# A change to a kernel

A Trainium2 kernel in raw Bass. Each change is traced through the code before it is run; then its result is given, and at the end why.

## The inputs

From the reference program:

~~~python
kernel_name = 'mk_seq_preln_d1_jaxref_r8_dc0886'
_drawn_inputs = setup_inputs
def setup_inputs(seed: int=0):
    np.random.seed(seed)
    _w = jnp.asarray
    def _L0_attn_setup():
        import jax, jax.numpy as jnp
        import numpy as np
        B, L, D = (2, 256, 128)
        H, HD = (16, 64)
        LD = 32
        key = jax.random.key(seed)
        ks = jax.random.split(key, 6)
        s = lambda fan_in: 1.0 / np.sqrt(fan_in)
        x_bld = jax.random.normal(ks[0], (B, L, D), dtype=jnp.float32)
        Wq = jax.random.normal(ks[1], (D, H, HD), dtype=jnp.float32) * s(D)
        Wkv_down = jax.random.normal(ks[2], (D, LD), dtype=jnp.float32) * s(D)
        Wk_up = jax.random.normal(ks[3], (LD, H, HD), dtype=jnp.float32) * s(LD)
        Wv_up = jax.random.normal(ks[4], (LD, H, HD), dtype=jnp.float32) * s(LD)
        Wout = jax.random.normal(ks[5], (H, HD, D), dtype=jnp.float32) * s(H * HD)
        return {'x_bld': x_bld, 'Wq': Wq, 'Wkv_down': Wkv_down, 'Wk_up': Wk_up, 'Wv_up': Wv_up, 'Wout': Wout}
    _L0_attn_in = _L0_attn_setup()
    def _L0_ffn_setup():
        import jax, jax.numpy as jnp
        import numpy as np
        TEMPERATURE = 0.5
        CAPACITY_FACTOR = 1.25
        TOP_K = 1
        key = jax.random.key(seed)
        ks = jax.random.split(key, 5)
        B, S, D, H, E = (4, 256, 128, 256, 8)
        s = 0.02
        return {'x': jax.random.normal(ks[0], (B, S, D), jnp.float32), 'gate_w': jax.random.normal(ks[1], (E, D), jnp.float32) * s, 'gate_b': jnp.zeros((E,), jnp.float32), 'rms_w': jnp.ones((E,), jnp.float32), 'w1': jax.random.normal(ks[2], (E, D, H), jnp.float32) * s, 'b1': jnp.zeros((E, H), jnp.float32), 'w2': jax.random.normal(ks[3], (E, H, D), jnp.float32) * s, 'b2': jnp.zeros((E, D), jnp.float32)}
    _L0_ffn_in = _L0_ffn_setup()
    _d = {'L0_attn_x_bld': _L0_attn_in['x_bld'], 'L0_attn_Wq': _L0_attn_in['Wq'], 'L0_attn_Wkv_down': _L0_attn_in['Wkv_down'], 'L0_attn_Wk_up': _L0_attn_in['Wk_up'], 'L0_attn_Wv_up': _L0_attn_in['Wv_up'], 'L0_attn_Wout': _L0_attn_in['Wout'], 'L0_ffn_gate_w': _L0_ffn_in['gate_w'], 'L0_ffn_gate_b': _L0_ffn_in['gate_b'], 'L0_ffn_rms_w': _L0_ffn_in['rms_w'], 'L0_ffn_w1': _L0_ffn_in['w1'], 'L0_ffn_b1': _L0_ffn_in['b1'], 'L0_ffn_w2': _L0_ffn_in['w2'], 'L0_ffn_b2': _L0_ffn_in['b2']}
    _x0 = _d['L0_attn_x_bld']
    _d['L0_attn_x_bld'] = jax.random.normal(jax.random.fold_in(jax.random.key(seed), 1), (32, 256, 128), dtype=_x0.dtype)
    del _x0
    return _d
def setup_inputs(seed=0):
    import zlib
    import numpy as np
    out = dict(_drawn_inputs(seed))
    spreads = {'L0_ffn_gate_b': (0.0, 0.1),
     'L0_ffn_rms_w': (1.0, 0.2),
     'L0_ffn_b1': (0.0, 0.1),
     'L0_ffn_b2': (0.0, 0.1)}
    factors = {}
    for name, (base, spread) in spreads.items():
        noise = np.random.default_rng([zlib.crc32(name.encode()), seed]).standard_normal(out[name].shape)
        drawn = base * np.exp(spread * noise) if base else spread * noise
        out[name] = jnp.asarray(drawn.astype(out[name].dtype))
    for name, factor in factors.items():
        out[name] = (out[name] * factor).astype(out[name].dtype)
    return out
~~~

## The kernel

This version passes the check below. Parts that the changes do not touch are left out, as marked.

~~~python
import concourse.bass as bass
from concourse import mybir
from contextlib import ExitStack
def preln_block(nc, x, Wq, Wkv, Wk_up, Wv_up, Wout, gate_w, gate_b, rms_w, w1, b1, w2, b2, out):
    F32, F32R, BF16 = mybir.dt.float32, mybir.dt.float32r, mybir.dt.bfloat16
    ALU, ACT, AX = mybir.AluOpType, mybir.ActivationFunctionType, mybir.AxisListType
    B, L, D = x.shape
    _, H, HD = Wq.shape
    C = Wkv.shape[1]
    E, _, FH = w1.shape
    P = 128
    G = P // C
    NG = H // G
    QT = L // P
    NT = B * QT
    NBUF = 3
    PR = 6
    HC = E * FH // P
    CH = 512
    CT = CH // P
    NC = NT // CT
    SQ = NT // 4
    EPS = 1e-5
    MASKED = -1.0e30
    KS = 3 * C
    PG = G * L + G * P
# ... lines 27 to 30 left out
    with keep:
        def sem(name):
            return keep.enter_context(nc.semaphore(name))
        def sb(name, shape, dt=F32, ctx=keep):
            return ctx.enter_context(nc.sbuf_tensor(name, shape, dt))
        X = sb("X", [P, NT, D])
# ... lines 37 to 40 left out
        ident = sb("ident", [P, P])
        w1_raw = sb("w1_raw", [P, E, FH])
        w2_sb = sb("w2_sb", [P, HC, D])
        banks = [keep.enter_context(nc.psum_tensor(f"bank{i}", [P, 512], F32)) for i in range(2)]
        SA = keep.enter_context(nc.psum_tensor("scores_q", [P, 3, 512], F32))
        SB_ = keep.enter_context(nc.psum_tensor("scores_k", [P, 3, 512], F32))
        with ExitStack() as a:
# ... lines 48 to 58 left out
            O = sb("O", [P, NG, L], F32, a)
# ... lines 60 to 69 left out
            A = sb("A", [P, H, C], F32, a)
# ... lines 71 to 100 left out
            def later(b, k):
                return not isinstance(b, int) or b >= k
            def turn(r, u, k):
                return r + (u + k) // NBUF, (u + k) % NBUF
            with nc.Block() as block:
                @block.sync
                def _(sp):
                    sp.dma_start(wq_sb, Wq.rearrange("d h k -> d (h k)")).then_inc(wq_in, 16)
                    sp.dma_start(wk_sb, Wk_up.rearrange("c h k -> c (h k)")).then_inc(wk_in, 16)
                    sp.dma_start(wv_sb, Wv_up.rearrange("c h k -> c (h k)")).then_inc(wk_in, 16)
                    sp.dma_start(X[:, 0:16, :], x_tiles[:, 0:16, :]).then_inc(x_in[0], 16)
                    sp.dma_start(wo_sb, Wout.rearrange("(g a) k o -> (a k) g o", a=2)).then_inc(wo_in, 16)
                    for n in range(1, 4):
                        sp.dma_start(X[:, 16 * n:16 * n + 16, :], x_tiles[:, 16 * n:16 * n + 16, :]).then_inc(x_in[n], 16)
                    sp.dma_start(w1_raw[:, :, :], w1.rearrange("e d f -> d e f")).then_inc(ffn_in, 16)
                    sp.dma_start(w2_sb[:, :, :], w2.rearrange("e (a p) d -> p (e a) d", p=P)).then_inc(ffn_in, 16)
                    def stack_q(b, r, u):
                        sp.wait_ge(q_lo_done, 2 * b + 2)
                        for j in range(G):
                            for k, src in enumerate((q_hi, q_lo, q_hi)):
                                sp.dma_start(Qs[u][k * C:(k + 1) * C, j::G, :].bitcast(F32),
                                             src[j * C:(j + 1) * C, :, :].bitcast(F32)).then_inc(q_stacked[u], 16)
                    def stack_m(b, r, u):
                        sp.wait_ge(m_done, b + 1)
                        for k, src in enumerate((m_hi, m_lo)):
                            sp.dma_start(Qs[u][KS + k:KS + k + 1, :, :].rearrange("o h (s q) -> o (h s) q", q=P).bitcast(F32),
                                         src[:, :].bitcast(F32)).then_inc(m_stacked[u], 16)
                    stack_q(0, 0, 0)
                    stack_q(1, 0, 1)
                    stack_m(0, 0, 0)
                    def step(i, r, u, ahead):
                        if ahead >= 2:
                            stack_q(i + 2, *turn(r, u, 2))
                        if ahead:
                            stack_m(i + 1, *turn(r, u, 1))
                    batches(sp, step)
                    sp.wait_ge(ffn_in, 32)
                @block.gpsimd
                def _(pool):
# ... lines 140 to 146 left out
                    def root(n):
                        pool.wait_ge(var_ready, n + 1)
                        pool.tensor_tensor(rstd[:, SQ * n:SQ * n + SQ], std[:, SQ * n:SQ * n + SQ], neg_half[:, :],
                                           ALU.pow).then_inc(rstd_done, 1)
                    pool.affine_select(out=mask[:, :, :], in_=mask[:, :, :], compare_op=ALU.is_ge, fill=MASKED, base=0,
                                       pattern=[[0, G], [-1, P]], channel_multiplier=1).then_inc(consts, 1)
                    W = C // NG
# ... lines 154 to 169 left out
                    def sum_probs(b, t, u):
                        blocks = Pr[(NG * u + t) % PR][:, :].rearrange("p (n q) -> p n q", q=P)
                        pool.wait_ge(masked, NG * b + t + 1)
                        pool.tensor_tensor(blocks[:, 3 * G:4 * G, :], blocks[:, 1:2 * G:2, :], blocks[:, 2 * G:3 * G, :],
                                           ALU.add).then_inc(summed, 1)
# ... lines 175 to 180 left out
                    def step(i, r, u, ahead):
                        mask_probs(i, 0, u)
                        sum_probs(i, 0, u)
                        mask_probs(i, 1, u)
                        if later(i, 1):
                            divide(i - 1)
                        mask_probs(i, 2, u)
                        sum_probs(i, 1, u)
                        sum_probs(i, 2, u)
                        mask_probs(i, 3, u)
                        sum_probs(i, 3, u)
                        if isinstance(i, int) and i + 1 < 4:
                            root(i + 1)
# ... lines 194 to 212 left out
                    def copy_xT(b):
                        act.wait_ge(xT_ready, b + 1)
                        act.activation(xnT[:, :], banks[0][:, 0:L], ACT.Copy).then_inc(xT_copied, 1)
                    def high_latents(b, u):
                        act.wait_ge(lat_ready, b + 1)
                        act.activation(Ls[u][0:KS, :], banks[0][0:KS, 0:L], ACT.Copy)
                        act.activation(Ln[u][:, :, :].rearrange("p s c -> p (s c)"), banks[0][:, L:L + QT * C],
                                       ACT.Copy).then_inc(lat_hi_done, 1)
# ... lines 221 to 227 left out
                    def copy_o(b, t):
                        act.wait_ge(o_ready, NG * b + t + 1)
                        if later(b, 1):
                            act.wait_ge(on_done, b)
                        act.activation(O[:, t, :], banks[int(t != 1)][:, 0:L], ACT.Copy).then_inc(o_copied, 1)
# ... lines 233 to 245 left out
                    def step(i, r, u, ahead):
                        if ahead >= 2:
                            copy_xT(i + 2)
                        exps(i, 0, u)
                        if ahead >= 2:
                            high_latents(i + 2, (u + 2) % NBUF)
                        exps(i, 1, u)
                        if ahead >= 2:
                            high_queries(i + 2, turn(r, u, 1))
                        exps(i, 2, u)
                        copy_o(i, 0)
                        copy_o(i, 1)
                        exps(i, 3, u)
                        copy_o(i, 2)
                        copy_o(i, 3)
                    batches(act, step)
                @block.vector
                def _(dve):
# ... lines 264 to 278 left out
                    def normalize(b):
                        if later(b, 1):
                            dve.wait_ge(xT_ready, b)
                        for s in range(QT):
                            n = bass.ds(b * QT + s, 1)
                            ins = dve.tensor_scalar(xn[:, s, :], X[:, n, :].rearrange("p o d -> p (o d)"),
                                                    mv[:, n, 0:1].rearrange("p o d -> p (o d)"), rstd[:, n],
                                                    ALU.subtract, ALU.mult)
                        ins.then_inc(xn_ready, 1)
                    def low_latents(b, u):
                        dve.wait_ge(lat_hi_done, b + 1)
                        dve.tensor_tensor(Ls[u][2 * C:KS, :], banks[0][2 * C:KS, 0:L], Ls[u][2 * C:KS, :].bitcast(F32),
                                          ALU.subtract).then_inc(lat_lo_done, 1)
                    def low_queries(b):
                        for k in range(2):
                            dve.wait_ge(q_hi_done, 2 * b + k + 1)
                            dve.tensor_tensor(q_lo[:, 2 * k:2 * k + 2, :].rearrange("p t q -> p (t q)"), banks[1 - k][:, :],
                                              q_hi[:, 2 * k:2 * k + 2, :].rearrange("p t q -> p (t q)").bitcast(F32),
                                              ALU.subtract).then_inc(q_lo_done, 1)
                    def maxima(b, t):
                        dve.wait_ge(scores_ready, NG * b + t + 1)
# ... lines 300 to 303 left out
                        dve.tensor_reduce(nmax[:, G * t:G * t + G, 1], SA[:, 1:3, :].rearrange("p a (j k) -> p (a j) k", k=L),
                                          axis=AX.X, op=ALU.max, negate=True).then_inc(max_done, 1)
                    def split_max(b, r, u):
                        dve.wait_ge(mT_ready, b + 1)
                        if later(b, 1):
                            rr, uu = turn(r, u, -1)
                            dve.wait_ge(m_stacked[uu], 32 * (rr + 1))
                        dve.tensor_copy(m_hi[:, :], banks[1][0:H * QT, 0:P]).then_inc(mhi_done, 1)
                        dve.wait_ge(mhi_done, b + 1)
                        dve.tensor_tensor(m_lo[:, :], banks[1][0:H * QT, 0:P], m_hi[:, :].bitcast(F32), ALU.subtract).then_inc(m_done, 1)
                    def invert_sums(b):
                        dve.wait_ge(d_ready, b + 1)
                        if later(b, 1):
                            dve.wait_ge(rdb_done, b)
                        dve.reciprocal(rden[:, :], banks[0][:, 0:L]).then_inc(rden_done, 1)
                    def spread_sums(b):
                        dve.wait_ge(rden_done, b + 1)
# ... lines 321 to 326 left out
                    def residual(b):
                        dve.wait_ge(out_ready, b + 1)
                        xb = X[:, bass.ds(b * QT, QT), :]
                        dve.tensor_tensor(xb, banks[0][:, 0:L].rearrange("p (s d) -> p s d", d=D), xb, ALU.add).then_inc(x1_done, 1)
                    token_stats(0)
                    dve.wait_ge(rstd_done, 1)
# ... lines 333 to 341 left out
                    def step(i, r, u, ahead):
                        if later(i, 1):
                            invert_sums(i - 1)
                        for t in range(NG):
                            if ahead:
                                maxima(i + 1, t)
                            if t == 0 and later(i, 1):
                                spread_sums(i - 1)
                            if t == 0 and ahead >= 2:
                                low_latents(i + 2, (u + 2) % NBUF)
                            if t == 1 and ahead >= 2:
                                low_queries(i + 2)
                            if t == 2 and ahead >= 3:
                                if later(i, NBUF):
                                    dve.wait_ge(rstd_done, 4)
                                normalize(i + 3)
                        if later(i, 1):
                            residual(i - 1)
                        if ahead:
                            split_max(i + 1, *turn(r, u, 1))
                        if isinstance(i, int) and i + 1 < 4:
                            token_stats(i + 1)
# ... lines 364 to 368 left out
                def _(pe):
# ... lines 370 to 395 left out
                    def transpose_x(b):
                        pe.wait_ge(xn_ready, b + 1)
                        for s in range(QT):
                            ins = pe.transpose(banks[0][:, s * P:s * P + P], xn[:, s, :], ident[:, :])
                        ins.then_inc(xT_ready, 1)
# ... lines 401 to 425 left out
                    def scores_T(b, t, u):
                        K = KS + 2
# ... lines 428 to 431 left out
                        pe.matmul(SB_[:, 2, :], Ls[u][0:K, P:L], Qs[u][0:K, G * t:G * t + G, P:L],
                                  start=True, stop=True).then_inc(scoresT_ready, 1)
                    def parts(u, t):
                        p = Pr[(4 * u + t) % PR]
                        for j in range(G):
                            yield 0, j, p[:, j * L:j * L + L], slice(0, L)
                        for j in range(G):
                            yield 1, j, p[:, G * L + j * P:G * L + j * P + P], slice(P, L)
                    def weigh(b, t, u, bank):
                        pe.wait_ge(masked, NG * b + t + 1)
                        for s, j, p, q in parts(u, t):
                            ins = pe.matmul(bank[C * j:C * j + C, q], Ln[u][:, s, :], p, start=(s == 0), stop=(s == 1),
                                            skip_group_check=True)
                        ins.then_inc(o_ready, 1)
                    def sums(b, u, bank, ts):
                        for t in ts:
                            pe.wait_ge(summed, NG * b + t + 1)
# ... lines 449 to 453 left out
                        if ts[-1] == NG - 1:
                            ins.then_inc(d_ready, 1)
                    def project(b, bank):
                        pe.wait_ge(on_done, b + 1)
                        for s in range(QT):
                            for t in range(NG):
                                ins = pe.matmul(bank[:, s * D:s * D + D], On[:, t, s * P:s * P + P], Wvo[:, t, :],
                                                start=(t == 0), stop=(t == NG - 1))
                        ins.then_inc(out_ready, 1)
                    def transpose_max():
                        pe.transpose(banks[1][0:H * QT, 0:P], nmax[:, :, :].rearrange("p h s -> p (h s)"),
                                     ident[:, :]).then_inc(mT_ready, 1)
                    for b in range(2):
                        if b:
# ... lines 468 to 481 left out
                    def step(i, r, u, ahead):
                        r1, u1 = turn(r, u, 1)
                        for t in range(NG):
                            if ahead:
                                if t == 0:
                                    pe.wait_ge(q_stacked[u1], 16 * 3 * G * (r1 + 1))
                                pe.wait_ge(max_done, NG * (i + 1) + t)
                                scores(i + 1, t, u1)
                            if t == 0:
                                if later(i, 1):
                                    pe.wait_ge(rden_done, i)
                                if ahead >= 2:
                                    transpose_x(i + 2)
                                pe.wait_ge(m_stacked[u], 32 * (r + 1))
                            if t > 0 or later(i, 1):
                                pe.wait_ge(exp_done, NG * i + t)
                            scores_T(i, t, u)
                            if t == 0 and ahead >= 2:
                                latents(i + 2)
                            if t == 1 and ahead >= 2:
                                if later(i, 1):
                                    pe.wait_ge(o_copied, NG * i)
                                else:
                                    pe.wait_ge(m_done, 1)
                                queries(i + 2, 0)
                                pe.wait_ge(lat_lo_done, i + 3)
                                queries(i + 2, 1)
                            if t == 2:
                                if ahead >= 2:
                                    pe.wait_ge(q_lo_done, 2 * i + 5)
                                else:
                                    pe.wait_ge(o_copied, NG * i)
                                weigh(i, 0, u, banks[1])
                                if ahead >= 2:
                                    pe.wait_ge(q_lo_done, 2 * i + 6)
                                weigh(i, 1, u, banks[0])
                            if t == 3:
                                pe.wait_ge(o_copied, NG * i + 2)
                                if later(i, 1):
                                    project(i - 1, banks[0])
                                weigh(i, 2, u, banks[1])
                        if later(i, 1):
                            pe.wait_ge(x1_done, i)
                        sums(i, u, banks[0], range(2))
                        pe.wait_ge(o_copied, NG * i + 3)
                        if ahead:
                            pe.wait_ge(max_done, NG * (i + 2))
                            transpose_max()
                        sums(i, u, banks[0], range(2, NG))
                        if ahead:
                            pe.wait_ge(m_done, i + 2)
                        weigh(i, 3, u, banks[1])
                    batches(pe, step)
                    pe.wait_ge(rden_done, B)
                    project(B - 1, banks[0])
        with ExitStack() as f:
            NH, RU = 4, 2
            w1_hi = sb("w1_hi", [P, E, FH], F32R, f)
            w1_lo = sb("w1_lo", [P, E, FH], F32R, f)
            b1_rows = sb("b1_rows", [HC, P], F32, f)
            b1_col = sb("b1_col", [P, HC], F32, f)
            gw = sb("gw", [E, D], F32, f)
            gw_hi = sb("gw_hi", [P, E], F32R, f)
            gw_lo = sb("gw_lo", [P, E], F32R, f)
            rows = sb("rows", [1, 2, E], F32, f)
            b2_rows = sb("b2_rows", [E, D], F32, f)
            ones = sb("ones", [E, P], F32, f)
            gate_bc = sb("gate_bc", [P, 2, E], F32, f)
            b2_bc = sb("b2_bc", [P, D], F32, f)
            mv2 = [sb(f"mv2_{u}", [P, CT, 2], F32, f) for u in range(2)]
            var_eps = sb("var_eps", [P, CT], F32, f)
            rstd2 = [sb(f"rstd2_{u}", [P, CT], F32, f) for u in range(2)]
# ... lines 554 to 556 left out
            x_hi = [sb(f"x_hi{u}", [P, CH], F32R, f) for u in range(2)]
            x_lo = [sb(f"x_lo{u}", [P, CH], F32R, f) for u in range(2)]
            hid = [sb(f"hid{k}", [P, CH], F32, f) for k in range(NH)]
            lg = sb("lg", [P, CT, E], F32, f)
            lg2 = sb("lg2", [P, CT, E], F32, f)
            ms = sb("ms", [P, CT], F32, f)
            rms = sb("rms", [P, CT], F32, f)
# ... lines 564 to 566 left out
            g = sb("g", [P, CT], F32, f)
            norm = [sb(f"norm{u}", [P, CT], F32, f) for u in range(2)]
            y = [sb(f"y{u}", [P, CT, D], F32, f) for u in range(2)]
            bank_xT, bank_lg = SB_[:, 0, :], SB_[:, 1, :]
            b1_in, b1_done, gw_in, b2_in, f_consts = sem("b1_in"), sem("b1_done"), sem("gw_in"), sem("b2_in"), sem("f_consts")
            gwT_ready, w1h_done, w_done, gwh_done, bc_ready, bc_done = [sem(n_) for n_ in
                ("gwT_ready", "w1h_done", "w_done", "gwh_done", "bc_ready", "bc_done")]
# ... lines 574 to 577 left out
                ("var_done", "rstd2_done", "xn2_done", "xT2_ready", "xhi_done", "xlo_done")]
            lg_ready, ms_done, rms_done, z_done, ez_done, norm_done = [sem(n_) for n_ in
                ("lg_ready", "ms_done", "rms_done", "z_done", "ez_done", "norm_done")]
            up_ready, hid_done, down_done, gate_step, bias_added, y_done = [sem(n_) for n_ in
                ("up_ready", "hid_done", "down_done", "gate_step", "bias_added", "y_done")]
            stored = [sem(f"stored{u}") for u in range(2)]
            def chunks(eng, step):
                for c in range(2):
                    step(c, 0, c, True)
                with eng.Fori(1, NC // 2 - 1) as r:
                    for u in range(2):
                        step(2 * r + u, r, u, True)
                for c in range(NC - 2, NC):
                    step(c, c // 2, c % 2, c + 1 < NC)
            def after(c, k):
                return not isinstance(c, int) or c >= k
            with nc.Block() as block:
                @block.sync
                def _(sp):
                    sp.dma_start(gw[:, :], gate_w).then_inc(gw_in, 16)
                    sp.dma_start(rows[:, 0, :], gate_b.rearrange("(o e) -> o e", o=1)).then_inc(gw_in, 16)
                    sp.dma_start(rows[:, 1, :], rms_w.rearrange("(o e) -> o e", o=1)).then_inc(gw_in, 16)
                    sp.dma_start(b2_rows[:, :], b2).then_inc(b2_in, 16)
                    sp.dma_start(b1_rows[:, :], b1.rearrange("e (a p) -> (e a) p", p=P)).then_inc(b1_in, 16)
                    def step(c, r, u, more):
                        sp.wait_ge(y_done, c + 1)
                        sp.dma_start(out_tiles[:, bass.ds(c * CT, CT), :], y[u][:, :, :]).then_inc(stored[u], 16)
                    chunks(sp, step)
                    for u in range(2):
                        sp.wait_ge(stored[u], 16 * (NC // 2))
                @block.gpsimd
                def _(pool):
                    pool.memset(half[:, :], -0.5)
                    pool.memset(ones[:, :], 1.0)
                    pool.memset(euler[:, :], 2.718281828459045).then_inc(f_consts, 1)
                    pool.wait_ge(f_consts, 1)
                    def rsqrt_var(c, u):
                        pool.wait_ge(var_done, c + 1)
                        pool.tensor_tensor(rstd2[u][:, :], var_eps[:, :], half[:, :], ALU.pow).then_inc(rstd2_done, 1)
                    def gates(c):
                        pool.wait_ge(ms_done, c + 1)
                        pool.tensor_tensor(rms[:, :], ms[:, :], half[:, :], ALU.pow).then_inc(rms_done, 1)
                        pool.wait_ge(z_done, c + 1)
                        pool.tensor_tensor(ez[:, :, :].rearrange("p j e -> p (j e)"), euler[:, :],
                                           z[:, :, :].rearrange("p j e -> p (j e)"), ALU.pow).then_inc(ez_done, 1)
                    rsqrt_var(0, 0)
                    gates(0)
                    def step(c, r, u, more):
                        if more:
                            rsqrt_var(c + 1, 1 - u)
                            gates(c + 1)
                    chunks(pool, step)
                @block.scalar
                def _(act):
                    act.activation(w1_hi[:, :, :], w1_raw[:, :, :], ACT.Copy).then_inc(w1h_done, 1)
                    def high_x(c, u):
                        act.wait_ge(xT2_ready, c + 1)
                        act.activation(x_hi[u][:, :], bank_xT, ACT.Copy).then_inc(xhi_done, 1)
                    high_x(0, 0)
                    act.wait_ge(gwT_ready, 1)
                    act.activation(b1_col[:, :], SB_[:, 1, E * CT:E * CT + HC], ACT.Copy).then_inc(b1_done, 1)
                    act.wait_ge(b1_done, 1)
                    def step(c, r, u, more):
                        for k in range(HC):
                            if more and k == 5:
                                high_x(c + 1, 1 - u)
                            act.wait_ge(up_ready, HC * c + k + 1)
                            if k >= NH or after(c, 1):
                                act.wait_ge(down_done, HC * c + k + 1 - NH)
                            act.activation(hid[k % NH][:, :], SA[:, k % RU, :], ACT.Gelu,
                                           bias=b1_col[:, k:k + 1]).then_inc(hid_done, 1)
                    chunks(act, step)
                @block.vector
                def _(dve):
                    steps = [0]
                    def normalize(c, u):
                        for k in range(CT):
                            n = bass.ds(c * CT + k, 1)
                            ins = dve.bn_stats(st2[:, k, :], X[:, n, :].rearrange("p o d -> p (o d)"))
                        ins.then_inc(st2_done, 1)
                        dve.wait_ge(st2_done, c + 1)
                        dve.sem_inc(aggrs_begun, 1)
                        for k in range(CT):
                            ins = dve.bn_aggr(mv2[u][:, k, :], st2[:, k, :])
                        ins.then_inc(fv, 1)
                        dve.wait_ge(fv, 6 * c + 1)
                        dve.tensor_scalar(var_eps[:, :], mv2[u][:, :, 1], EPS, None, ALU.add).then_inc(var_done, 1)
                        dve.wait_ge(rstd2_done, c + 1)
                        if after(c, 1):
                            dve.wait_ge(xT2_ready, c)
                        for k in range(CT):
                            n = bass.ds(c * CT + k, 1)
                            ins = dve.tensor_scalar(xn2[:, k, :], X[:, n, :].rearrange("p o d -> p (o d)"), mv2[u][:, k, 0:1],
                                                    rstd2[u][:, k:k + 1], ALU.subtract, ALU.mult)
                        ins.then_inc(xn2_done, 1)
                    def low_x(c, u):
                        dve.wait_ge(xhi_done, c + 1)
                        dve.tensor_tensor(x_lo[u][:, :], bank_xT, x_hi[u][:, :].bitcast(F32), ALU.subtract).then_inc(xlo_done, 1)
                    def gate_in(c):
                        dve.wait_ge(lg_ready, c + 1)
                        dve.tensor_tensor(lg[:, :, :], bank_lg[:, 0:CT * E].rearrange("p (j e) -> p j e", e=E),
                                          gate_bc[:, 0:1, :].to_broadcast([P, CT, E]), ALU.add).then_inc(fv, 1)
                        dve.wait_ge(fv, 6 * c + 2)
                        dve.tensor_tensor(lg2[:, :, :], lg[:, :, :], lg[:, :, :], ALU.mult).then_inc(fv, 1)
                        dve.wait_ge(fv, 6 * c + 3)
                        dve.tensor_reduce(g[:, :], lg2[:, :, :], axis=AX.X, op=ALU.add).then_inc(fv, 1)
                        dve.wait_ge(fv, 6 * c + 4)
                        dve.tensor_scalar(ms[:, :], g[:, :], 1.0 / E, 1.1920928955078125e-07, ALU.mult, ALU.add).then_inc(ms_done, 1)
                    def gate_out(c, u):
                        dve.wait_ge(rms_done, c + 1)
                        dve.tensor_tensor(lg2[:, :, :], lg[:, :, :], rms[:, :].unsqueeze(2).to_broadcast([P, CT, E]), ALU.mult).then_inc(fv, 1)
                        dve.wait_ge(fv, 6 * c + 5)
                        dve.tensor_tensor(lg[:, :, :], lg2[:, :, :], gate_bc[:, 1:2, :].to_broadcast([P, CT, E]), ALU.mult).then_inc(fv, 1)
                        dve.wait_ge(fv, 6 * c + 6)
                        dve.tensor_reduce(zmax[:, :], lg[:, :, :], axis=AX.X, op=ALU.max).then_inc(gate_step, 1)
                        dve.wait_ge(gate_step, 5 * c + 1)
                        dve.tensor_tensor(z[:, :, :], lg[:, :, :], zmax[:, :].unsqueeze(2).to_broadcast([P, CT, E]), ALU.subtract).then_inc(z_done, 1)
                        dve.wait_ge(ez_done, c + 1)
                        dve.tensor_reduce(ms[:, :], ez[:, :, :], axis=AX.X, op=ALU.add).then_inc(gate_step, 1)
                        dve.wait_ge(gate_step, 5 * c + 2)
                        dve.reciprocal(g[:, :], ms[:, :]).then_inc(gate_step, 1)
                        dve.wait_ge(gate_step, 5 * c + 3)
                        dve.tensor_scalar(zmax[:, :], g[:, :], 1e-06, None, ALU.add).then_inc(gate_step, 1)
                        dve.wait_ge(gate_step, 5 * c + 4)
                        dve.reciprocal(ms[:, :], zmax[:, :]).then_inc(gate_step, 1)
                        dve.wait_ge(gate_step, 5 * c + 5)
                        dve.tensor_tensor(norm[u][:, :], g[:, :], ms[:, :], ALU.mult).then_inc(norm_done, 1)
                    def finish(c, r, u):
                        dve.wait_ge(down_done, HC * c + HC)
                        if after(c, 2):
                            dve.wait_ge(stored[u], 16 * r)
                        dve.tensor_tensor(y[u][:, :, :], banks[u][:, :].rearrange("p (j d) -> p j d", d=D),
                                          b2_bc[:, :].unsqueeze(1).to_broadcast([P, CT, D]), ALU.add).then_inc(bias_added, 1)
                        dve.wait_ge(norm_done, c + 1)
                        dve.wait_ge(bias_added, c + 1)
                        for k in range(CT):
                            n = bass.ds(c * CT + k, 1)
                            ins = dve.scalar_tensor_tensor(y[u][:, k, :], y[u][:, k, :], norm[u][:, k:k + 1],
                                                           X[:, n, :].rearrange("p o d -> p (o d)"), ALU.mult, ALU.add)
                        ins.then_inc(y_done, 1)
                    normalize(0, 0)
                    dve.wait_ge(w1h_done, 1)
                    dve.tensor_tensor(w1_lo[:, :, :], w1_raw[:, :, :], w1_hi[:, :, :].bitcast(F32), ALU.subtract)
                    dve.wait_ge(gwT_ready, 1)
                    dve.tensor_copy(gw_hi[:, :], SB_[:, 2, 0:E]).then_inc(gwh_done, 1)
                    dve.wait_ge(gwh_done, 1)
                    dve.tensor_tensor(gw_lo[:, :], SB_[:, 2, 0:E], gw_hi[:, :].bitcast(F32), ALU.subtract)
                    dve.tensor_copy(gate_bc[:, 0, :], SB_[:, 2, E:2 * E])
                    dve.tensor_scalar(gate_bc[:, 1, :], SB_[:, 2, 2 * E:3 * E], 2.0, None, ALU.mult)
                    dve.tensor_copy(b2_bc[:, :], SB_[:, 2, D:2 * D]).then_inc(w_done, 1)
                    low_x(0, 0)
                    dve.wait_ge(w_done, 1)
                    gate_in(0)
                    gate_out(0, 0)
                    def step(c, r, u, more):
                        if more:
                            normalize(c + 1, 1 - u)
                            low_x(c + 1, 1 - u)
                            gate_in(c + 1)
                            gate_out(c + 1, 1 - u)
                        finish(c, r, u)
                    chunks(dve, step)
                @block.tensor
                def _(pe):
                    pe.wait_ge(gw_in, 48)
                    pe.wait_ge(b2_in, 16)
                    pe.wait_ge(f_consts, 1)
                    pe.wait_ge(b1_in, 16)
                    pe.transpose(SB_[:, 1, E * CT:E * CT + HC], b1_rows[:, :], ident[0:HC, 0:HC])
                    pe.transpose(SB_[:, 2, 0:E], gw[:, :], ident[0:E, 0:E])
                    pe.matmul(SB_[:, 2, E:3 * E], ones[0:1, :], rows[:, :, :].rearrange("o a e -> o (a e)"), start=True, stop=True)
                    pe.matmul(SB_[:, 2, D:2 * D], ones[:, :], b2_rows[:, :], start=True, stop=True).then_inc(gwT_ready, 1)
                    def transpose_x(c):
                        pe.wait_ge(xn2_done, c + 1)
                        if after(c, 1):
                            pe.wait_ge(xlo_done, c)
                        for k in range(CT):
                            ins = pe.transpose(bank_xT[:, k * P:k * P + P], xn2[:, k, :], ident[:, :])
                        ins.then_inc(xT2_ready, 1)
                    def logits(c, u):
                        pe.wait_ge(xlo_done, c + 1)
                        if after(c, 1):
                            pe.wait_ge(ms_done, c)
                        for k in range(CT):
                            tok = slice(k * P, k * P + P)
                            for m, (xs, gs) in enumerate(((x_hi, gw_hi), (x_hi, gw_lo), (x_lo, gw_hi))):
                                ins = pe.matmul(bank_lg[:, k * E:k * E + E], xs[u][:, tok], gs[:, :], start=(m == 0), stop=(m == 2))
                        ins.then_inc(lg_ready, 1)
                    def up(c, k, u):
                        if k >= RU or after(c, 1):
                            pe.wait_ge(hid_done, HC * c + k + 1 - RU)
                        unit = slice(k % 2 * P, k % 2 * P + P)
                        for m, (ws, xs) in enumerate(((w1_hi, x_hi), (w1_lo, x_hi), (w1_hi, x_lo))):
                            ins = pe.matmul(SA[:, k % RU, :], ws[:, k // 2, unit], xs[u][:, :], start=(m == 0), stop=(m == 2))
                        ins.then_inc(up_ready, 1)
                    def down(c, k, u):
                        pe.wait_ge(hid_done, HC * c + k + 1)
                        for j in range(CT):
                            ins = pe.matmul(banks[u][:, j * D:j * D + D], hid[k % NH][:, j * P:j * P + P], w2_sb[:, k, :],
                                            start=(k == 0 and j == 0), stop=(k == HC - 1), skip_group_check=True)
                        ins.then_inc(down_done, 1)
                    transpose_x(0)
                    pe.wait_ge(w_done, 1)
                    pe.wait_ge(b1_done, 1)
                    logits(0, 0)
                    def step(c, r, u, more):
                        up(c, 0, u)
                        if after(c, 2):
                            pe.wait_ge(y_done, c - 1)
                        for k in range(1, HC):
                            up(c, k, u)
                            down(c, k - 1, u)
                            if more and k == 4:
                                transpose_x(c + 1)
                            if more and k == 7:
                                logits(c + 1, 1 - u)
                        down(c, HC - 1, u)
                    chunks(pe, step)
_INS = ["L0_attn_x_bld", "L0_attn_Wq", "L0_attn_Wkv_down", "L0_attn_Wk_up", "L0_attn_Wv_up", "L0_attn_Wout", "L0_ffn_gate_w",
        "L0_ffn_gate_b", "L0_ffn_rms_w", "L0_ffn_w1", "L0_ffn_b1", "L0_ffn_w2", "L0_ffn_b2"]
def kernel(**inputs):
    import numpy as _np
    import concourse.bacc as _bacc
    from concourse import mybir as _mybir
    from concourse.bass_utils import run_bass_kernel_spmd as _run
    nc = _bacc.Bacc("TRN2", target_bir_lowering=False, num_devices=1)
    arrays, args = {}, []
    for name in _INS:
        a = _np.ascontiguousarray(inputs[name])
        arrays[f"in_{name}"] = a
        args.append(nc.dram_tensor(f"in_{name}", a.shape, _mybir.dt.from_np(a.dtype), kind="ExternalInput").ap())
    shape = inputs["L0_attn_x_bld"].shape
    args.append(nc.dram_tensor("out_0", shape, _mybir.dt.float32, kind="ExternalOutput").ap())
    preln_block(nc, *args)
    r = _run(nc, [arrays], core_ids=[0])
    return r.results[0]["out_0"]
~~~

## The check

Each version is built for the chip and then run in the instruction-level simulator with its race detector on. The run must end, and the outputs must be finite and agree with the reference within bounds. A version can fail by a data race, a semaphore race, a deadlock, NaN or inf, wrong values, a read of memory that it has not written, or a refusal by the build. The simulator fills memory that was never written with NaN and refuses most reads of bytes that still belong to an earlier tile.

## Change 1, to the kernel above

~~~diff
--- before.py
+++ after.py
@@ -535,9 +535,11 @@
                     pe.wait_ge(rden_done, B)
                     project(B - 1, banks[0])
         with ExitStack() as f:
-            NH, RU = 4, 2
+            NH, RU, LAG = 4, 3, 2
             w1_hi = sb("w1_hi", [P, E, FH], F32R, f)
             w1_lo = sb("w1_lo", [P, E, FH], F32R, f)
+            w2_hi = sb("w2_hi", [P, HC, D], F32R, f)
+            w2_lo = sb("w2_lo", [P, HC, D], F32R, f)
             b1_rows = sb("b1_rows", [HC, P], F32, f)
             b1_col = sb("b1_col", [P, HC], F32, f)
             gw = sb("gw", [E, D], F32, f)
@@ -547,7 +549,7 @@
             b2_rows = sb("b2_rows", [E, D], F32, f)
             ones = sb("ones", [E, P], F32, f)
             gate_bc = sb("gate_bc", [P, 2, E], F32, f)
-            b2_bc = sb("b2_bc", [P, D], F32, f)
+            b2_col = sb("b2_col", [D, 1], F32, f)
             mv2 = [sb(f"mv2_{u}", [P, CT, 2], F32, f) for u in range(2)]
             var_eps = sb("var_eps", [P, CT], F32, f)
             rstd2 = [sb(f"rstd2_{u}", [P, CT], F32, f) for u in range(2)]
@@ -557,6 +559,9 @@
             x_hi = [sb(f"x_hi{u}", [P, CH], F32R, f) for u in range(2)]
             x_lo = [sb(f"x_lo{u}", [P, CH], F32R, f) for u in range(2)]
             hid = [sb(f"hid{k}", [P, CH], F32, f) for k in range(NH)]
+            h_hi = [sb(f"h_hi{k}", [P, CH], F32R, f) for k in range(NH)]
+            h_lo = [sb(f"h_lo{k}", [P, CH], F32R, f) for k in range(NH)]
+            yT = sb("yT", [P, CH], F32, f)
             lg = sb("lg", [P, CT, E], F32, f)
             lg2 = sb("lg2", [P, CT, E], F32, f)
             ms = sb("ms", [P, CT], F32, f)
@@ -567,7 +572,7 @@
             g = sb("g", [P, CT], F32, f)
             norm = [sb(f"norm{u}", [P, CT], F32, f) for u in range(2)]
             y = [sb(f"y{u}", [P, CT, D], F32, f) for u in range(2)]
-            bank_xT, bank_lg = SB_[:, 0, :], SB_[:, 1, :]
+            bank_xT, bank_lg, bank_y = SB_[:, 0, :], SB_[:, 1, :], SB_[:, 2, :]
             b1_in, b1_done, gw_in, b2_in, f_consts = sem("b1_in"), sem("b1_done"), sem("gw_in"), sem("b2_in"), sem("f_consts")
             gwT_ready, w1h_done, w_done, gwh_done, bc_ready, bc_done = [sem(n_) for n_ in
                 ("gwT_ready", "w1h_done", "w_done", "gwh_done", "bc_ready", "bc_done")]
@@ -578,8 +583,9 @@
                 ("var_done", "rstd2_done", "xn2_done", "xT2_ready", "xhi_done", "xlo_done")]
             lg_ready, ms_done, rms_done, z_done, ez_done, norm_done = [sem(n_) for n_ in
                 ("lg_ready", "ms_done", "rms_done", "z_done", "ez_done", "norm_done")]
-            up_ready, hid_done, down_done, gate_step, bias_added, y_done = [sem(n_) for n_ in
-                ("up_ready", "hid_done", "down_done", "gate_step", "bias_added", "y_done")]
+            up_ready, hhi_done, hid_done, hlo_done, down_done = [sem(n_) for n_ in
+                ("up_ready", "hhi_done", "hid_done", "hlo_done", "down_done")]
+            gate_step, yT_done, yT_turned, y_done = [sem(n_) for n_ in ("gate_step", "yT_done", "yT_turned", "y_done")]
             stored = [sem(f"stored{u}") for u in range(2)]
             def chunks(eng, step):
                 for c in range(2):
@@ -630,6 +636,7 @@
                 @block.scalar
                 def _(act):
                     act.activation(w1_hi[:, :, :], w1_raw[:, :, :], ACT.Copy).then_inc(w1h_done, 1)
+                    act.activation(w2_hi[:, :, :], w2_sb[:, :, :], ACT.Copy).then_inc(w1h_done, 1)
                     def high_x(c, u):
                         act.wait_ge(xT2_ready, c + 1)
                         act.activation(x_hi[u][:, :], bank_xT, ACT.Copy).then_inc(xhi_done, 1)
@@ -644,7 +651,9 @@
                             act.wait_ge(up_ready, HC * c + k + 1)
                             if k >= NH or after(c, 1):
                                 act.wait_ge(down_done, HC * c + k + 1 - NH)
-                            act.activation(hid[k % NH][:, :], SA[:, k % RU, :], ACT.Gelu,
+                            act.activation(h_hi[k % NH][:, :], SA[:, (HC * u + k) % RU, :], ACT.Gelu,
+                                           bias=b1_col[:, k:k + 1]).then_inc(hhi_done, 1)
+                            act.activation(hid[k % NH][:, :], SA[:, (HC * u + k) % RU, :], ACT.Gelu,
                                            bias=b1_col[:, k:k + 1]).then_inc(hid_done, 1)
                     chunks(act, step)
                 @block.vector
@@ -683,7 +692,7 @@
                         dve.tensor_reduce(g[:, :], lg2[:, :, :], axis=AX.X, op=ALU.add).then_inc(fv, 1)
                         dve.wait_ge(fv, 6 * c + 4)
                         dve.tensor_scalar(ms[:, :], g[:, :], 1.0 / E, 1.1920928955078125e-07, ALU.mult, ALU.add).then_inc(ms_done, 1)
-                    def gate_out(c, u):
+                    def gate_max(c):
                         dve.wait_ge(rms_done, c + 1)
                         dve.tensor_tensor(lg2[:, :, :], lg[:, :, :], rms[:, :].unsqueeze(2).to_broadcast([P, CT, E]), ALU.mult).then_inc(fv, 1)
                         dve.wait_ge(fv, 6 * c + 5)
@@ -692,6 +701,7 @@
                         dve.tensor_reduce(zmax[:, :], lg[:, :, :], axis=AX.X, op=ALU.max).then_inc(gate_step, 1)
                         dve.wait_ge(gate_step, 5 * c + 1)
                         dve.tensor_tensor(z[:, :, :], lg[:, :, :], zmax[:, :].unsqueeze(2).to_broadcast([P, CT, E]), ALU.subtract).then_inc(z_done, 1)
+                    def gate_out(c, u):
                         dve.wait_ge(ez_done, c + 1)
                         dve.tensor_reduce(ms[:, :], ez[:, :, :], axis=AX.X, op=ALU.add).then_inc(gate_step, 1)
                         dve.wait_ge(gate_step, 5 * c + 2)
@@ -702,41 +712,60 @@
                         dve.reciprocal(ms[:, :], zmax[:, :]).then_inc(gate_step, 1)
                         dve.wait_ge(gate_step, 5 * c + 5)
                         dve.tensor_tensor(norm[u][:, :], g[:, :], ms[:, :], ALU.mult).then_inc(norm_done, 1)
+                    def low_hidden(c, k):
+                        dve.wait_ge(hid_done, HC * c + k + 1)
+                        dve.tensor_tensor(h_lo[k % NH][:, :], hid[k % NH][:, :], h_hi[k % NH][:, :].bitcast(F32),
+                                          ALU.subtract).then_inc(hlo_done, 1)
+                    def add_bias(c, u):
+                        dve.wait_ge(down_done, HC * c + HC)
+                        if after(c, 1):
+                            dve.wait_ge(yT_turned, c)
+                        dve.tensor_scalar(yT[:, :], banks[u][:, :], b2_col[:, :], None, ALU.add).then_inc(yT_done, 1)
                     def finish(c, r, u):
-                        dve.wait_ge(down_done, HC * c + HC)
+                        dve.wait_ge(yT_turned, c + 1)
                         if after(c, 2):
                             dve.wait_ge(stored[u], 16 * r)
-                        dve.tensor_tensor(y[u][:, :, :], banks[u][:, :].rearrange("p (j d) -> p j d", d=D),
-                                          b2_bc[:, :].unsqueeze(1).to_broadcast([P, CT, D]), ALU.add).then_inc(bias_added, 1)
                         dve.wait_ge(norm_done, c + 1)
-                        dve.wait_ge(bias_added, c + 1)
                         for k in range(CT):
                             n = bass.ds(c * CT + k, 1)
-                            ins = dve.scalar_tensor_tensor(y[u][:, k, :], y[u][:, k, :], norm[u][:, k:k + 1],
+                            ins = dve.scalar_tensor_tensor(y[u][:, k, :], bank_y[:, k * D:k * D + D], norm[u][:, k:k + 1],
                                                            X[:, n, :].rearrange("p o d -> p (o d)"), ALU.mult, ALU.add)
                         ins.then_inc(y_done, 1)
                     normalize(0, 0)
                     dve.wait_ge(w1h_done, 1)
                     dve.tensor_tensor(w1_lo[:, :, :], w1_raw[:, :, :], w1_hi[:, :, :].bitcast(F32), ALU.subtract)
+                    dve.wait_ge(w1h_done, 2)
+                    dve.tensor_tensor(w2_lo[:, :, :], w2_sb[:, :, :], w2_hi[:, :, :].bitcast(F32), ALU.subtract)
                     dve.wait_ge(gwT_ready, 1)
                     dve.tensor_copy(gw_hi[:, :], SB_[:, 2, 0:E]).then_inc(gwh_done, 1)
                     dve.wait_ge(gwh_done, 1)
                     dve.tensor_tensor(gw_lo[:, :], SB_[:, 2, 0:E], gw_hi[:, :].bitcast(F32), ALU.subtract)
                     dve.tensor_copy(gate_bc[:, 0, :], SB_[:, 2, E:2 * E])
                     dve.tensor_scalar(gate_bc[:, 1, :], SB_[:, 2, 2 * E:3 * E], 2.0, None, ALU.mult)
-                    dve.tensor_copy(b2_bc[:, :], SB_[:, 2, D:2 * D]).then_inc(w_done, 1)
+                    dve.tensor_copy(b2_col[:, :], SB_[:, 2, D:D + 1]).then_inc(w_done, 1)
                     low_x(0, 0)
                     dve.wait_ge(w_done, 1)
                     gate_in(0)
+                    gate_max(0)
                     gate_out(0, 0)
                     def step(c, r, u, more):
+                        for k in range(HC):
+                            if more and k == 2:
+                                normalize(c + 1, 1 - u)
+                            if k == 4 and after(c, 1):
+                                finish(c - 1, r - (1 - u), 1 - u)
+                            if more and k == 6:
+                                low_x(c + 1, 1 - u)
+                            if more and k == 9:
+                                gate_in(c + 1)
+                            if more and k == 11:
+                                gate_max(c + 1)
+                            low_hidden(c, k)
+                        add_bias(c, u)
                         if more:
-                            normalize(c + 1, 1 - u)
-                            low_x(c + 1, 1 - u)
-                            gate_in(c + 1)
                             gate_out(c + 1, 1 - u)
-                        finish(c, r, u)
                     chunks(dve, step)
+                    finish(NC - 1, NC // 2 - 1, 1)
                 @block.tensor
                 def _(pe):
                     pe.wait_ge(gw_in, 48)
@@ -746,7 +775,7 @@
                     pe.transpose(SB_[:, 1, E * CT:E * CT + HC], b1_rows[:, :], ident[0:HC, 0:HC])
                     pe.transpose(SB_[:, 2, 0:E], gw[:, :], ident[0:E, 0:E])
                     pe.matmul(SB_[:, 2, E:3 * E], ones[0:1, :], rows[:, :, :].rearrange("o a e -> o (a e)"), start=True, stop=True)
-                    pe.matmul(SB_[:, 2, D:2 * D], ones[:, :], b2_rows[:, :], start=True, stop=True).then_inc(gwT_ready, 1)
+                    pe.matmul(SB_[:, 2, D:D + 1], b2_rows[:, :], ones[:, 0:1], start=True, stop=True).then_inc(gwT_ready, 1)
                     def transpose_x(c):
                         pe.wait_ge(xn2_done, c + 1)
                         if after(c, 1):
@@ -766,33 +795,48 @@
                     def up(c, k, u):
                         if k >= RU or after(c, 1):
                             pe.wait_ge(hid_done, HC * c + k + 1 - RU)
+                        bank = SA[:, (HC * u + k) % RU, :]
                         unit = slice(k % 2 * P, k % 2 * P + P)
                         for m, (ws, xs) in enumerate(((w1_hi, x_hi), (w1_lo, x_hi), (w1_hi, x_lo))):
-                            ins = pe.matmul(SA[:, k % RU, :], ws[:, k // 2, unit], xs[u][:, :], start=(m == 0), stop=(m == 2))
+                            ins = pe.matmul(bank, ws[:, k // 2, unit], xs[u][:, :], start=(m == 0), stop=(m == 2))
                         ins.then_inc(up_ready, 1)
                     def down(c, k, u):
                         pe.wait_ge(hid_done, HC * c + k + 1)
+                        pe.wait_ge(hlo_done, HC * c + k + 1)
+                        for m, (ws, hs) in enumerate(((w2_hi, h_hi), (w2_lo, h_hi), (w2_hi, h_lo))):
+                            ins = pe.matmul(banks[u][:, :], ws[:, k, :], hs[k % NH][:, :], start=(k == 0 and m == 0),
+                                            stop=(k == HC - 1 and m == 2))
+                        ins.then_inc(down_done, 1)
+                    def turn_y(c):
+                        pe.wait_ge(yT_done, c + 1)
+                        if after(c, 1):
+                            pe.wait_ge(y_done, c)
                         for j in range(CT):
-                            ins = pe.matmul(banks[u][:, j * D:j * D + D], hid[k % NH][:, j * P:j * P + P], w2_sb[:, k, :],
-                                            start=(k == 0 and j == 0), stop=(k == HC - 1), skip_group_check=True)
-                        ins.then_inc(down_done, 1)
+                            ins = pe.transpose(bank_y[:, j * D:j * D + D], yT[:, j * P:j * P + P], ident[:, :])
+                        ins.then_inc(yT_turned, 1)
                     transpose_x(0)
                     pe.wait_ge(w_done, 1)
                     pe.wait_ge(b1_done, 1)
                     logits(0, 0)
                     def step(c, r, u, more):
-                        up(c, 0, u)
-                        if after(c, 2):
-                            pe.wait_ge(y_done, c - 1)
-                        for k in range(1, HC):
+                        for k in range(HC):
                             up(c, k, u)
-                            down(c, k - 1, u)
-                            if more and k == 4:
+                            if k >= LAG:
+                                if k == LAG and after(c, 2):
+                                    pe.wait_ge(yT_done, c - 1)
+                                down(c, k - LAG, u)
+                            elif after(c, 1):
+                                down(c - 1, HC + k - LAG, 1 - u)
+                            if k == 3 and after(c, 1):
+                                turn_y(c - 1)
+                            if more and k == 5:
                                 transpose_x(c + 1)
-                            if more and k == 7:
+                            if more and k == 8:
                                 logits(c + 1, 1 - u)
-                        down(c, HC - 1, u)
                     chunks(pe, step)
+                    for k in range(HC - LAG, HC):
+                        down(NC - 1, k, 1)
+                    turn_y(NC - 1)
 _INS = ["L0_attn_x_bld", "L0_attn_Wq", "L0_attn_Wkv_down", "L0_attn_Wk_up", "L0_attn_Wv_up", "L0_attn_Wout", "L0_ffn_gate_w",
         "L0_ffn_gate_b", "L0_ffn_rms_w", "L0_ffn_w1", "L0_ffn_b1", "L0_ffn_w2", "L0_ffn_b2"]
 def kernel(**inputs):
~~~

### Trace

1. The hunks, in order. Constants: P=128, C=32, HC=16, CH=512, CT=4, NT=64, NC=16.
   - Constants: `RU` goes from 2 to 3, `LAG = 2` is new, and `w2_hi`/`w2_lo` are added.
   - `b2_bc` becomes `b2_col [D,1]`.
   - New tiles `h_hi[4]`, `h_lo[4]` and `yT`; new view `bank_y = SB_[:, 2, :]`.
   - Semaphores: `hhi_done`, `hlo_done`, `yT_done`, `yT_turned` are added; `bias_added` is removed.
   - ScalarE: copies `w2_hi` (second `w1h_done`), then runs two Gelus per unit from `SA[:, (HC * u + k) % RU, :]`.
   - VectorE: `gate_out` is split, `low_hidden` and `add_bias` are added, `finish` reads `bank_y`, the step is interleaved, and a final `finish` follows the loop.
   - TensorE: b2 matmul is swapped, `up` uses the rotated bank, `down` is three F32R matmuls, and `turn_y` is added. `down` lags by two units, with a tail after the loop.

2. Space. Growth is 16 KiB (w2 halves) + 16 KiB (h halves) + 2 KiB (`yT`) − about 0.5 KiB. The large printed tiles of this phase sum to roughly 125 KiB: X 32, raw weights 16, w1 halves 16, w2 halves 16, x halves 8, hid and h halves 24, y 4 and small ones. That is far from the roughly 208 KiB the Trainium skill gives as usable in "SBUF — State Buffer". The lines left out hide some tiles, but the margin is wide.

3. Setup. Are the `w2` halves written before use? ScalarE writes `w2_hi` and raises `w1h_done` to 2. VectorE executes `dve.wait_ge(w1h_done, 2)`, writes `w2_lo`, and later raises `w_done`, for which TensorE waits before `logits(0, 0)`. The b2 matmul has lhsT `b2_rows [8,128]` and rhs `ones[:, 0:1]`, giving [128,1], the sum over E, one value per output feature. `b2_col` copies it from column D of bank 2. This closes.

4. Layout of the second product. `w2[unit, d]` stationary and `h[unit, token]` moving give `banks[u][d, token]`. The per-partition scalar `b2_col` is thus the right bias. Transposing each 128-column block gives token by feature, as `finish` expects. One group covers the whole bank, with `start` only at k=0, m=0. `finish` has one PSUM tensor input, which is legal.

5. Hidden slots. For global unit n, ScalarE waits `down_done >= n-3`, meaning down of n−4 is finished, and that down waited for `hlo_done >= n-3`. So `h_hi`, `h_lo` and `hid` of slot n%4 are all free. VectorE waits on `hid_done`, raised by the later Gelu; ScalarE is strict FIFO by the skill's PSUM page, and the later completion covers the `h_hi` write. This closes.

6. Output path. `down(c,0)` for c=2 waits `yT_done >= 1`, the read of `banks[0]` by `add_bias(0)`. `add_bias(c)` waits `yT_turned >= c` before rewriting `yT`. `turn_y(c)` waits `y_done >= c`, so `finish(c-1)` has left `bank_y`. The setup reads of bank 2 precede `w_done`. For `finish` arguments: c=3, r=1, u=1 calls `finish(2, 1, 0)`, waiting `stored[0] >= 16`, one store. c=14 calls `finish(13, 6, 1)`, waiting 96, the six stores of chunks 1 to 11. This closes.

7. Does the new interleaving lock up? At step c, TensorE k=3 reaches `turn_y(c-1)`. It needs `add_bias(c-1)`, which needs down unit 15 of c−1, issued at k=1; its `hlo_done` was raised before `add_bias`. `turn_y(c-1)` also needs `y_done >= c-1`, from `finish(c-2)` in VectorE step c−1 at k=4. VectorE at k=4 waits for the turn, with lows 0 to 3 done; TensorE needs only lows 0 and 1 by then. `transpose_x(c+1)` at k=5 comes after down 3, needing low 3 and `normalize` at k=2. ScalarE takes `high_x` before unit 5, and `low_x` at VectorE k=6 follows. `logits` at k=8 needs low 6 and `low_x`; `gate_in` is at k=9. No cycle appears.

8. Now the rotating SA bank. Is `(HC * u + k) % RU` continuous over chunks, as the wait `hid_done >= HC * c + k + 1 - RU` assumes? That wait covers global unit n−3.
   - Chunk 0: n=0..15 use banks 0,1,2,...,0 (n=15 in bank 0).
   - Chunk 1, u=1: n=16 uses 16%3=1, n=17 uses 2, n=18 uses 0; n=29 uses 2, n=30 uses 0, n=31 uses 1. Continuous so far: n=16 waits 14, covering n=13 in bank 1.
   - Chunk 2, u=0: the index restarts at 0. n=32 uses bank 0, n=33 bank 1, n=34 bank 2.
   The period is two chunks, 32 units, and 32 mod 3 is 2, so the rotation breaks there.

9. At `up(2, 0, 0)`, c=2, k=0: the wait is `hid_done >= 30`, meaning unit n=29 is finished. But bank 0 was last filled by n=30, whose two Gelus read `SA[:, 0, :]`; the second raises `hid_done` to 31. The bank is free only at 31.

10. Does another wait supply 31? The previous TensorE instruction group is `down(1, 13, 1)` at k=15, waiting `hid_done >= 30` and `hlo_done >= 30`, both about unit n=29. `transpose_x` and `logits` lie earlier, at k=5 and k=8. Nothing else stands between that down and `up(2, 0, 0)`. VectorE's `hlo_done` 30 carries nothing about unit 30 either. The write and the Gelu reads of unit 30 are unordered.

11. The next unit repeats it. `up(2, 1, 0)` writes bank 1, last used by n=31, needing `hid_done` 32. It waits 31, and the intervening `down(1, 14, 1)` waits 31 too. Bank 2 at n=34 was last used by n=29 and is safe. The same break recurs at every even chunk from 2 to 14.

12. How likely is contact? After unit 29 completes, ScalarE starts unit 30's two 512-column Gelus. TensorE has only `down(1, 13, 1)` (after its low half) before three matmuls into the same bank. Each Gelu takes over half a microsecond by the skill's ScalarE formula, so overlap is plausible as well as unordered. The skill's PSUM page says a TensorE write against a ScalarE read in one bank and quadrant collides. Stale sums read by the Gelu would also follow, but the unordered access comes first.

13. Weighing. Weights, bias, slots, transposes, store counts and queue order close. The one fault is the SA bank rotation across the odd-to-even chunk boundary, first met at chunk 2, unit 0. It exists on every schedule as a missing order, ahead of any wrong value it may cause. The forecast is a data race on a PSUM bank between the up-projection matmul and the Gelu reads.

Verdict before the run: it fails with a data race (chance of passing: 3 in 100).

### Result

The version failed with a data race.

~~~text
PsumBankConflict: PSUM bank conflict (core 0): PE WRITE(scores_q) and the earlier Activation READ(scores_q) both use PSUM bank 2, partitions 0-31, and nothing orders them: the earlier instruction is Activation instruction #495 and engine PE is only synchronized with Activation instructions through #493.
Prior Instruction I-3960 : ACT Activation out=[dt.float32@hid2_set:[[512, 128], [1, 512]]] in=[dt.float32@scores_q_set:[[1536, 128], [1, 512]], dt.float32@b1_col_set+14:[[16, 128], [1, 1]], 1, 0] func=ActivationFunctionType.Gelu  update:S[hid_done]++1
Current Instruction I-5494 :  PE Matmult wait:S[hid_done]>=R[PE_tmp_5491] out=[dt.float32@scores_q_set:[[1536, 128], [1, 512]]] in=[dt.float32r@x_hi0_set:[[512, 128], [1, 512]], dt.float32r@w1_hi_set:[[2048, 128], [1, 128]]] start_tensor_calc=True stop_tensor_calc=False tile_size=(128, 128) tile_position=(0, 0) 
~~~

## Trying a fix

Steps 8 to 11 found this. The reader, bias `b1_col` +14 into `hid2`, is Activation #495, the second Gelu of k=14; PE, at k=0 with `x_hi0`, is ordered only through #493, k=13. At even-chunk starts, units 0 and 1 need one more `hid_done`.

~~~diff
--- before.py
+++ after.py
@@ -795,5 +795,5 @@
                     def up(c, k, u):
                         if k >= RU or after(c, 1):
-                            pe.wait_ge(hid_done, HC * c + k + 1 - RU)
+                            pe.wait_ge(hid_done, HC * c + k + 1 - RU + int(u == 0 and k < 2))
                         bank = SA[:, (HC * u + k) % RU, :]
                         unit = slice(k % 2 * P, k % 2 * P + P)
~~~

Units 32 and 33 now wait for 31 and 32, the finished Gelus of units 30 and 31, the last readers of their banks; unit 34 already matched. Those Gelus need `down_done` 27 and 28, and `down(1, 13, 1)` has by then been issued as the 30th, so no cycle arises. No space or semaphore is added. The remaining risk is a fault in later chunks that the stopped run hid, or wrong values. Chance of passing: 88 in 100.

The patched version passed the check.

The run ended without a race and within the bounds, so the seams at every even chunk from 2 to 14 held; the patched version was not run on a chip. The patch cures the fault: counts 31 and 32 are exactly what units 32 and 33 need. It gives up one unit of run-ahead at those two units, and keeps three banks. Unit 34's wait already covers more than its bank needs.

## Why change 1 failed

The deciding rule comes from the code: a wait for unit n-RU by itself protects a bank only if the bank's last user is unit n-RU or an earlier unit. Before the change the index was `k % RU` with `RU` = 2, and 16 is a multiple of 2, so the wait covered the last user at every seam.

A chip is exposed too: the Trainium skill's PSUM page says a TensorE write and a ScalarE read at once in one bank and quadrant collide and return wrong data. The failing version was not run on a chip.

The trace in hindsight. The forecast was right, and by the real cause. Steps 8 to 10 decided it.

Step 12 has one false phrase, "Stale sums read by the Gelu": unit 30's Gelu would meet unit 32's newer sums, since the matmul overwrites the bank.

The failing result stops at the first seam; the patched version ran past the later ones too. The order claims of steps 5 to 7 and the space sum stand in lines that the patched version keeps, and it passed.

To carry over. When a ring of PSUM banks changes size, find the last earlier user of the bank for each of the first `RU` units after every seam of the index expression, here where `HC * u + k` restarts after 32 units, and check that the reuse wait, or another order, covers that user.
